# Setup path of the layer kernel: load semaphores for the norm weights and the turn in which TensorE computes the second and third adaLN products

A Trainium2 kernel in raw Bass, reviewed for correctness before it was run.

## The reference

~~~python
import numpy as np
import jax
import jax.numpy as jnp
def _softmax(x, axis=-1):
    return jax.nn.softmax(x, axis=axis)
def _gelu(x):
    return jax.nn.gelu(x, approximate=True)
def _silu(x):
    return jax.nn.silu(x)
def _sigmoid(x):
    return jax.nn.sigmoid(x)
def _layernorm(x, axis=-1, eps=1e-05):
    m = jnp.mean(x, axis=axis, keepdims=True)
    v = jnp.var(x, axis=axis, keepdims=True)
    return (x - m) / jnp.sqrt(v + eps)
def _scatter_add(tgt, idx, src, axis=0):
    return tgt.at[idx].add(src)
def _segment_sum(src, seg, n):
    return jax.ops.segment_sum(src, seg, n)
kernel_name = 'mk_pixart_seq_d1_seqx_r4_6361f2'
def setup_inputs(seed: int=0):
    np.random.seed(seed)
    _w = jnp.asarray
    def _rec_inputs():
        import jax
        import jax.numpy as jnp
        _rk = jax.random.key(seed)
        x = -0.0002928 + 1 * jax.random.normal(jax.random.fold_in(_rk, 1), (32, 256, 256), jnp.float32)
        _lenS = 256 - jax.random.randint(jax.random.fold_in(_rk, 7), (32,), 0, max(1, 256 // 4) + 1, jnp.int32)
        _lenS2 = 77 - jax.random.randint(jax.random.fold_in(_rk, 8), (32,), 0, max(1, 77 // 4) + 1, jnp.int32)
        cond_1024 = 0.000887014 + 1.03683 * jax.random.normal(jax.random.fold_in(_rk, 11), (32, 256), jnp.float32)
        _ctx_1024P = jax.random.normal(jax.random.fold_in(_rk, 12), (32, 16, 256), jnp.float32)
        _ctx_1024c = jax.random.dirichlet(jax.random.fold_in(_rk, 512), 0.3 * jnp.ones((16,), jnp.float32), (32, 77))
        _ctx_1024t = jnp.einsum('bsk,bkd->bsd', _ctx_1024c, _ctx_1024P)
        _ctx_1024t = _ctx_1024t * jax.lax.rsqrt(jnp.mean(jnp.square(_ctx_1024t)) + 1e-12) * 0.953939
        ctx_1024 = 0.00086875 + 0.999764 * (_ctx_1024t + 0.3 * jax.random.normal(jax.random.fold_in(_rk, 612), (32, 77, 256), jnp.float32))
        return (x, cond_1024, ctx_1024)
    x, cond_1024, ctx_1024 = _rec_inputs()
    def _L0_xcond_setup():
        import jax, jax.numpy as jnp
        import numpy as np
        import math
        D_MODEL = 256
        N_HEADS = 16
        HEAD_DIM = D_MODEL // N_HEADS
        D_FF = 1024
        EPS = 1e-05
        ROPE_BASE = 10000.0
        def _rope(t):
            L, Dh = (t.shape[1], t.shape[-1])
            half = Dh // 2
            inv_freq = 1.0 / ROPE_BASE ** (jnp.arange(half, dtype=t.dtype) / half)
            ang = jnp.arange(L, dtype=t.dtype)[:, None] * inv_freq[None, :]
            cos = jnp.cos(ang)[None, :, None, :]
            sin = jnp.sin(ang)[None, :, None, :]
            t1, t2 = (t[..., :half], t[..., half:])
            return jnp.concatenate([t1 * cos - t2 * sin, t2 * cos + t1 * sin], axis=-1)
        def _adaln(x, emb, w, b):
            e = emb[:, 0, :]
            gb = e @ w.T + b
            gamma, beta = jnp.split(gb, 2, axis=-1)
            mu = x.mean(-1, keepdims=True)
            var = x.var(-1, keepdims=True)
            xn = (x - mu) * jax.lax.rsqrt(var + EPS)
            return xn * (1.0 + gamma[:, None, :]) + beta[:, None, :]
        def _attn(q, k, v):
            scale = 1.0 / math.sqrt(HEAD_DIM)
            scores = jnp.einsum('bqhd,bkhd->bhqk', q, k) * scale
            w = jax.nn.softmax(scores, axis=-1)
            out = jnp.einsum('bhqk,bkhd->bqhd', w, v)
            B, Lq = (out.shape[0], out.shape[1])
            return out.reshape(B, Lq, D_MODEL)
        key = jax.random.key(seed)
        ks = jax.random.split(key, 24)
        s = 0.02
        inp = {'x': jax.random.normal(ks[0], (2, 512, D_MODEL), jnp.float32), 'noise_emb': jax.random.normal(ks[1], (2, 1, D_MODEL), jnp.float32), 'context': jax.random.normal(ks[2], (2, 256, D_MODEL), jnp.float32), 'ln1_w': jax.random.normal(ks[3], (2 * D_MODEL, D_MODEL), jnp.float32) * s, 'ln1_b': jax.random.normal(ks[4], (2 * D_MODEL,), jnp.float32) * s, 'ln2_w': jax.random.normal(ks[5], (2 * D_MODEL, D_MODEL), jnp.float32) * s, 'ln2_b': jax.random.normal(ks[6], (2 * D_MODEL,), jnp.float32) * s, 'ln3_w': jax.random.normal(ks[7], (2 * D_MODEL, D_MODEL), jnp.float32) * s, 'ln3_b': jax.random.normal(ks[8], (2 * D_MODEL,), jnp.float32) * s, 'qkv_w': jax.random.normal(ks[9], (3 * D_MODEL, D_MODEL), jnp.float32) * s, 'sa_out_w': jax.random.normal(ks[10], (D_MODEL, D_MODEL), jnp.float32) * s, 'q_w': jax.random.normal(ks[11], (D_MODEL, D_MODEL), jnp.float32) * s, 'k_w': jax.random.normal(ks[12], (D_MODEL, D_MODEL), jnp.float32) * s, 'v_w': jax.random.normal(ks[13], (D_MODEL, D_MODEL), jnp.float32) * s, 'ca_out_w': jax.random.normal(ks[14], (D_MODEL, D_MODEL), jnp.float32) * s, 'ffn_w1': jax.random.normal(ks[15], (D_FF, D_MODEL), jnp.float32) * s, 'ffn_b1': jax.random.normal(ks[16], (D_FF,), jnp.float32) * s, 'ffn_w2': jax.random.normal(ks[17], (D_MODEL, D_FF), jnp.float32) * s, 'ffn_b2': jax.random.normal(ks[18], (D_MODEL,), jnp.float32) * s}
        return inp
    _L0_xcond_all = _L0_xcond_setup()
    _L0_xcond_in = {k: v for k, v in _L0_xcond_all.items() if k in ('ln1_w', 'ln1_b', 'ln2_w', 'ln2_b', 'ln3_w', 'ln3_b', 'qkv_w', 'sa_out_w', 'q_w', 'k_w', 'v_w', 'ca_out_w', 'ffn_w1', 'ffn_b1', 'ffn_w2', 'ffn_b2')}
    del _L0_xcond_all
    return {'x': x, 'cond_1024': cond_1024, 'ctx_1024': ctx_1024, 'L0_xcond_ln1_w': _L0_xcond_in['ln1_w'], 'L0_xcond_ln1_b': _L0_xcond_in['ln1_b'], 'L0_xcond_ln2_w': _L0_xcond_in['ln2_w'], 'L0_xcond_ln2_b': _L0_xcond_in['ln2_b'], 'L0_xcond_ln3_w': _L0_xcond_in['ln3_w'], 'L0_xcond_ln3_b': _L0_xcond_in['ln3_b'], 'L0_xcond_qkv_w': _L0_xcond_in['qkv_w'], 'L0_xcond_sa_out_w': _L0_xcond_in['sa_out_w'], 'L0_xcond_q_w': _L0_xcond_in['q_w'], 'L0_xcond_k_w': _L0_xcond_in['k_w'], 'L0_xcond_v_w': _L0_xcond_in['v_w'], 'L0_xcond_ca_out_w': _L0_xcond_in['ca_out_w'], 'L0_xcond_ffn_w1': _L0_xcond_in['ffn_w1'], 'L0_xcond_ffn_b1': _L0_xcond_in['ffn_b1'], 'L0_xcond_ffn_w2': _L0_xcond_in['ffn_w2'], 'L0_xcond_ffn_b2': _L0_xcond_in['ffn_b2']}
def reference(x, cond_1024, ctx_1024, L0_xcond_ln1_w, L0_xcond_ln1_b, L0_xcond_ln2_w, L0_xcond_ln2_b, L0_xcond_ln3_w, L0_xcond_ln3_b, L0_xcond_qkv_w, L0_xcond_sa_out_w, L0_xcond_q_w, L0_xcond_k_w, L0_xcond_v_w, L0_xcond_ca_out_w, L0_xcond_ffn_w1, L0_xcond_ffn_b1, L0_xcond_ffn_w2, L0_xcond_ffn_b2):
    import jax
    import jax.numpy as jnp
    def _L0_xcond_ref(x, noise_emb, context, ln1_w, ln1_b, ln2_w, ln2_b, ln3_w, ln3_b, qkv_w, sa_out_w, q_w, k_w, v_w, ca_out_w, ffn_w1, ffn_b1, ffn_w2, ffn_b2):
        import jax, jax.numpy as jnp
        import numpy as np
        import math
        D_MODEL = 256
        N_HEADS = 16
        HEAD_DIM = D_MODEL // N_HEADS
        D_FF = 1024
        EPS = 1e-05
        ROPE_BASE = 10000.0
        def _rope(t):
            L, Dh = (t.shape[1], t.shape[-1])
            half = Dh // 2
            inv_freq = 1.0 / ROPE_BASE ** (jnp.arange(half, dtype=t.dtype) / half)
            ang = jnp.arange(L, dtype=t.dtype)[:, None] * inv_freq[None, :]
            cos = jnp.cos(ang)[None, :, None, :]
            sin = jnp.sin(ang)[None, :, None, :]
            t1, t2 = (t[..., :half], t[..., half:])
            return jnp.concatenate([t1 * cos - t2 * sin, t2 * cos + t1 * sin], axis=-1)
        def _adaln(x, emb, w, b):
            e = emb[:, 0, :]
            gb = e @ w.T + b
            gamma, beta = jnp.split(gb, 2, axis=-1)
            mu = x.mean(-1, keepdims=True)
            var = x.var(-1, keepdims=True)
            xn = (x - mu) * jax.lax.rsqrt(var + EPS)
            return xn * (1.0 + gamma[:, None, :]) + beta[:, None, :]
        def _attn(q, k, v):
            scale = 1.0 / math.sqrt(HEAD_DIM)
            scores = jnp.einsum('bqhd,bkhd->bhqk', q, k) * scale
            w = jax.nn.softmax(scores, axis=-1)
            out = jnp.einsum('bhqk,bkhd->bqhd', w, v)
            B, Lq = (out.shape[0], out.shape[1])
            return out.reshape(B, Lq, D_MODEL)
        B, L, D = x.shape
        L_ctx = context.shape[1]
        res = x
        xn = _adaln(x, noise_emb, ln1_w, ln1_b)
        qkv = xn @ qkv_w.T
        q, k, v = jnp.split(qkv, 3, axis=-1)
        q = _rope(q.reshape(B, L, N_HEADS, HEAD_DIM))
        k = _rope(k.reshape(B, L, N_HEADS, HEAD_DIM))
        v = v.reshape(B, L, N_HEADS, HEAD_DIM)
        sa = _attn(q, k, v) @ sa_out_w.T
        x = res + sa
        res = x
        xn = _adaln(x, noise_emb, ln2_w, ln2_b)
        q = _rope((xn @ q_w.T).reshape(B, L, N_HEADS, HEAD_DIM))
        k = _rope((context @ k_w.T).reshape(B, L_ctx, N_HEADS, HEAD_DIM))
        v = (context @ v_w.T).reshape(B, L_ctx, N_HEADS, HEAD_DIM)
        ca = _attn(q, k, v) @ ca_out_w.T
        x = res + ca
        res = x
        xn = _adaln(x, noise_emb, ln3_w, ln3_b)
        h = jax.nn.gelu(xn @ ffn_w1.T + ffn_b1, approximate=False)
        x = res + (h @ ffn_w2.T + ffn_b2)
        return x
    x = _L0_xcond_ref(x, cond_1024[:, None, :], ctx_1024, L0_xcond_ln1_w, L0_xcond_ln1_b, L0_xcond_ln2_w, L0_xcond_ln2_b, L0_xcond_ln3_w, L0_xcond_ln3_b, L0_xcond_qkv_w, L0_xcond_sa_out_w, L0_xcond_q_w, L0_xcond_k_w, L0_xcond_v_w, L0_xcond_ca_out_w, L0_xcond_ffn_w1, L0_xcond_ffn_b1, L0_xcond_ffn_w2, L0_xcond_ffn_b2)
    return x
_drawn_inputs = setup_inputs
def setup_inputs(seed=0):
    import zlib
    import numpy as np
    out = dict(_drawn_inputs(seed))
    spreads = {}
    factors = {'L0_xcond_ln1_b': 29.496,
     'L0_xcond_ln2_w': 8.0,
     'L0_xcond_ln2_b': 8.0,
     'L0_xcond_ln3_b': 8.0,
     'L0_xcond_q_w': 8.0,
     'L0_xcond_k_w': 8.0,
     'L0_xcond_ffn_b1': 7.608,
     'L0_xcond_ffn_b2': 2.889}
    for name, (base, spread) in spreads.items():
        noise = np.random.default_rng([zlib.crc32(name.encode()), seed]).standard_normal(out[name].shape)
        drawn = base * np.exp(spread * noise) if base else spread * noise
        out[name] = jnp.asarray(drawn.astype(out[name].dtype))
    for name, factor in factors.items():
        out[name] = (out[name] * factor).astype(out[name].dtype)
    return out
~~~

## The kernel before

This version passed the check below.

Parts that the change does not touch are left out, as marked.

~~~python
from contextlib import ExitStack
import concourse.bass as bass
from concourse import mybir
B, L, D, H, DH, DFF, LC = 32, 256, 256, 16, 16, 1024, 77
P = 128
NT = L // P
NC = D // P
NF = DFF // P
NPAIR = H // 2
SROW = P // 2
NS = 3 * DH
NSM = NS + 2
VW = 32
GRP = P // VW
NG = H // GRP
LCE = LC + LC % 2
EPS = 1e-5
SCALE = 1.0 / DH ** 0.5
A_STACKS = NPAIR
B_STACKS = NPAIR // 2 + 2
A_MAX, B_MAX = NT * NPAIR, NT * NPAIR // 2
A_EXP, B_EXP = H, H // 2
NSLOT = 8
PHASE = {"L": 2, "N": 1, "A": 0, "B": -1, "T": -2, "F": -3}
FIRST_LOOP, END_LOOP = 4, B - 2
# ... lines 26 to 60 left out
def of_batch(step):
# ... lines 62 to 64 left out
    return run
def run_turns(eng, reuses, body, setup=None, first=-2):
    def peeled(t):
        body(*(Batch(None, t + off) if 0 <= t + off < B else None for off in PHASE.values()))
    for t in range(first, FIRST_LOOP):
        if setup and t in setup:
            setup[t]()
        peeled(t)
    with eng.Fori(FIRST_LOOP, END_LOOP) as i:
        for r in reuses:
            r.turn_before(Batch(i, 0))
        body(*(Batch(i, off) for off in PHASE.values()))
    for r in reuses:
        r.turn_before(Batch(None, END_LOOP))
    for t in range(END_LOOP, B + 3):
        peeled(t)
def layer_kernel(nc, x, ctx, cond_t, rope, wqkv, wsa, wq, wkv, wca, w1, w2, lnw, lnb, b1, b2, out):
    f32, f32r = mybir.dt.float32, mybir.dt.float32r
    ALU, ACT, AX = mybir.AluOpType, mybir.ActivationFunctionType, mybir.AxisListType
    x_d = x.rearrange("b (t p) d -> b p t d", p=P)
    out_d = out.rearrange("b (t p) d -> b p t d", p=P)
    with ExitStack() as es:
        def sb(name, shape, dt=f32):
            return es.enter_context(nc.sbuf_tensor(name, shape, dt))
        def sem(name):
            return es.enter_context(nc.semaphore(name))
        def event(name, per, inc=1):
            return Event(sem(name), per, inc, HELD)
        sources = [("qkv", NC * 3 * D, wqkv), ("sa", NC * D, wsa), ("q", NC * D, wq), ("kv", NC * 2 * D, wkv),
                   ("w1", NC * DFF, w1), ("w2", NF * D, w2), ("ca", NC * D, wca)]
        names, total = {}, 0
        for n, cols, src in sources:
            names[n] = (total, cols, src)
            total += cols
        w_hi, w_lo = sb("w_hi", [P, total], f32r), sb("w_lo", [P, total], f32r)
        def weight(name, chunks):
            a, cols, _ = names[name]
            return (w_hi[:, a:a + cols].rearrange("p (c n) -> p c n", c=chunks),
                    w_lo[:, a:a + cols].rearrange("p (c n) -> p c n", c=chunks))
        ident, ident_r = sb("ident", [P, P]), sb("ident_r", [P, P], f32r)
        rope_t = sb("rope_t", [P, NT, 3, 8])
        gb = sb("gb", [P, 3, 4, B])
        lnb_t = sb("lnb_t", [P, 12])
        b1_t, b2_t = sb("b1_t", [P, NF]), sb("b2_t", [P, D])
        minus_half = sb("minus_half", [P, NT])
        fence = {s: sb(f"fence_{s}", [P, 1]) for s in "ABC"}
        act_fence = sb("act_fence", [P, 1])
        pool_fence = sb("pool_fence", [P, 32])
        cond_s = sb("cond_s", [P, NC, B])
        x_in, xa, xt, xc = (sb(n, [P, NT, D]) for n in ("x_in", "xa", "xt", "xc"))
        ctx_in = sb("ctx_in", [LC, D])
        xn = {"A": sb("xn_A", [P, NT, D]), "B": sb("xn_BC", [P, NT, D])}
        xn["C"] = xn["B"]
        stats = {s: sb(f"stats_{s}", [P, NT, 6]) for s in "ABC"}
        mv = {s: sb(f"mv_{s}", [P, NT, 2]) for s in "ABC"}
        ve = {s: sb(f"ve_{s}", [P, NT]) for s in "ABC"}
        rstd = {s: sb(f"rstd_{s}", [P, NT]) for s in "ABC"}
        t_f = sb("t_f", [P, NC, L])
        t_hi = {s: sb(f"t_hi_{s}", [P, NC, L], f32r) for s in "ABC"}
        t_lo = {s: sb(f"t_lo_{s}", [P, NC, L], f32r) for s in "ABC"}
        c_hi, c_lo = sb("c_hi", [P, NC, LC], f32r), sb("c_lo", [P, NC, LC], f32r)
        rot_c = sb("rot_c", [P, NT, 2 * D])
        rot_s = sb("rot_s", [P, 2 * D])
        rk_c, rk_s = sb("rk_c", [LC, D]), sb("rk_s", [LC, D])
        q_nat = sb("q_nat", [P, NT, H, SROW], f32r)
        k_nat = sb("k_nat", [P, NT, H, SROW], f32r)
        q_st = {s: sb(f"q_st_{s}", [P, NPAIR, L], f32r) for s in "AB"}
        k_st_a = sb("k_st_a", [P, NPAIR, L], f32r)
        k_st_b = sb("k_st_b", [P, NPAIR, 2, P], f32r)
        v_a = sb("v_a", [P, NT, H, VW])
        v_b = sb("v_b", [LC, H, VW])
        mx = {s: sb(f"mx_{s}", [P, NT, H]) for s in "AB"}
        nm = {s: sb(f"nm_{s}", [P, NT, 2, 2, NPAIR], f32r) for s in "AB"}
        m_rows_t = sb("m_rows_t", [4 * H, L], f32r)
        m_t = {"A": m_rows_t[0:2 * H, :], "B": m_rows_t[2 * H:4 * H, :]}
        probs = sb("probs", [P, NSLOT, 2 * L])
        o_st = sb("o_st", [P, 2, 2 * L])
        rden = sb("rden", [P, NT, H])
        o_n = sb("o_n", [P, NT, D])
        o_hi, o_lo = sb("o_hi", [P, NC, L], f32r), sb("o_lo", [P, NC, L], f32r)
        h_f = sb("h_f", [P, 2, 2 * L])
        h_hi, h_lo = sb("h_hi", [P, NF, L], f32r), sb("h_lo", [P, NF, L], f32r)
        psum = {}
        for name in ("gen", "maxs", "exps", "pvs"):
            pair = es.enter_context(nc.psum_tensor(name, [P, 2 * 512], f32))
            psum[name, 0], psum[name, 1] = pair[:, 0:512], pair[:, 512:1024]
        ld_first, ld_qkv, ld_w1, ld_rest = (sem(n) for n in ("ld_first", "ld_qkv", "ld_w1", "ld_rest"))
        w_hi_ready, w_lo_ready, w2_lo_ready = sem("w_hi_ready"), sem("w_lo_ready"), sem("w2_lo_ready")
        pool_zeroed, const_ready = sem("pool_zeroed"), sem("const_ready")
        gb_product, gb_ready = sem("gb_product"), sem("gb_ready")
        HELD = (w_hi_ready, 1)
        x_loaded, ctx_loaded, out_stored = (event(n, 1, 16) for n in ("x_loaded", "ctx_loaded", "out_stored"))
        xa_loaded, xt_copied, xc_made = event("xa_loaded", 1, 16), event("xt_copied", 1), event("xc_made", 1)
        def per_layer(what, stages, per, inc=1):
            return {s: event(f"{s}_{what}", per[s] if isinstance(per, dict) else per, inc) for s in stages}
        stat_done, mv_done, var_done = (per_layer(n, "ABC", k) for n, k in (("stat", NT), ("mv", NT), ("var", 1)))
        rstd_done, xn_done, ln_t = (per_layer(n, "ABC", k) for n, k in (("rstd", 1), ("xn", NT), ("lnT", 1)))
        t_done, thi_done, tlo_done = (per_layer(n, "ABC", k) for n, k in (("t", NC), ("thi", 1), ("tlo", 1)))
        ctx_t, ctx_hi, ctx_lo = event("ctx_t", 1), event("ctx_hi", 1), event("ctx_lo", 1)
        a_proj, b_kv, b_q = event("a_proj", NT + 1), event("b_kv", 1), event("b_q", 1)
        v_ready = per_layer("v", "AB", 1)
        TILES = {"A": NT, "B": NT + 1}
        cos_done, sin_done = (per_layer(n, "AB", TILES) for n in ("cos", "sin"))
        rot_done = per_layer("rot", "AB", {s: 2 * n for s, n in TILES.items()})
        PIECES = {"A": 2 * NT, "B": NT + 1}
        nhi_done = per_layer("nhi", "AB", PIECES)
        nlo_done = per_layer("nlo", "AB", PIECES)
        STACKS, MAXES, EXPS = ({"A": a, "B": b} for a, b in ((A_STACKS, B_STACKS), (A_MAX, B_MAX), (A_EXP, B_EXP)))
        st_t = per_layer("stT", "AB", STACKS)
        qst_done = per_layer("qst", "AB", NPAIR // 2)
        kst_done = per_layer("kst", "AB", NPAIR // 2)
        score, mx_done = per_layer("score", "AB", MAXES), per_layer("mx", "AB", MAXES)
        nmhi_done, nm_done = per_layer("nmhi", "AB", NT), per_layer("nm", "AB", NT)
        m_tr, m_copied, m_rows = (per_layer(n, "AB", 1) for n in ("mT", "mcopy", "mrows"))
        m_rows = {s: Event(e.sem, 2, 16, HELD) for s, e in m_rows.items()}
        shifted, p_done = per_layer("shifted", "AB", EXPS), per_layer("p", "AB", EXPS)
        pv, o_copied = per_layer("pv", "AB", NG), per_layer("ocopy", "AB", 2)
        o_nat, rden_done, on_done = (per_layer(n, "AB", NT) for n in ("onat", "rden", "on"))
        o_tr, ohi_done, olo_done = (per_layer(n, "AB", 1) for n in ("oT", "ohi", "olo"))
        proj_out = per_layer("proj", "ABC", 1)
        res_done = per_layer("res", "ABC", 1)
        table_loaded = event("table_loaded", 2)
        f1, gelu_done = event("f1", NF // 2), event("gelu", NF)
        hhi_done, hlo_done = event("hhi", NF // 2), event("hlo", NF // 2)
        bank_uses = [("Fout", ("gen", 0), res_done["C"], 1),
                     ("BlnT", ("gen", 1), t_done["B"], NC),
                     ("NlnT", ("gen", 1), t_done["A"], NC),
                     ("Bkv", ("gen", 1), v_ready["B"], 1)]
        for k in range(NPAIR // 2):
            bank_uses += [(f"Aqst{k}", ("exps", 0), qst_done["A"], k + 1),
                          (f"Akst{k}", ("exps", 1), kst_done["A"], k + 1)]
        bank_uses += [(f"Ascore{k}", ("maxs", k % 2), mx_done["A"], k + 1) for k in range(A_MAX)]
        bank_uses += [(f"Tshift{k}", ("exps", k % 2), p_done["B"], k + 1) for k in range(B_EXP)]
        bank_uses += [(f"Tpv{k}", ("pvs", k), o_copied["B"], k + 1) for k in range(2)]
        bank_uses += [("AmT", ("maxs", 0), m_copied["A"], 1),
                      ("Ton0", ("exps", 0), on_done["B"], 1), ("Ton1", ("exps", 1), on_done["B"], 2),
                      ("Bq", ("pvs", 0), sin_done["B"], NT + 1),
                      ("ToT", ("maxs", 1), olo_done["B"], 1),
                      ("Tout", ("maxs", 0), res_done["B"], 1)]
        bank_uses += [(f"Ashift{k}", ("exps", k % 2), p_done["A"], k + 1) for k in range(A_EXP)]
        bank_uses += [("Apv0", ("pvs", 0), o_copied["A"], 1)]
        bank_uses += [("Nqk0", ("gen", 1), sin_done["A"], 1)]
        b_stack_banks = (("gen", 0), ("pvs", 1))
        bank_uses += [(f"Bkst{k}", b_stack_banks[k % 2], kst_done["B"], 2 * k + 2) for k in range(2)]
        bank_uses += [(f"Bqst{k}", b_stack_banks[k % 2], qst_done["B"], k + 1) for k in range(NPAIR // 2)]
        bank_uses += [(f"Bscore{k}", ("maxs", k % 2), mx_done["B"], k + 1) for k in range(B_MAX)]
        bank_uses += [("Apv1", ("pvs", 1), o_copied["A"], 2),
                      ("TlnT", ("gen", 0), t_done["C"], NC),
                      ("Nqk1", ("gen", 0), sin_done["A"], 2),
                      ("BmT", ("maxs", 0), m_copied["B"], 1)]
        bank_uses += [(f"Tf{k}", ("maxs", 1 - k % 2), gelu_done, 2 * k + 2) for k in range(NF // 2)]
        bank_uses += [("Aon0", ("exps", 0), on_done["A"], 1), ("Aon1", ("exps", 1), on_done["A"], 2),
                      ("AoT", ("exps", 0), olo_done["A"], 1),
                      ("Aout", ("exps", 1), res_done["A"], 1),
                      ("Nv", ("gen", 1), v_ready["A"], 1),
                      ("ActxT", ("gen", 0), ctx_lo, 1)]
        bank_of = {name: where for name, where, _, _ in bank_uses}
        def bank(name):
            return psum[bank_of[name]]
        def halves(t):
            return t[:].rearrange("p c n -> p (c n)")
        flat_probs = probs[:].rearrange("p a b -> p (a b)")
        after_qkv = names["qkv"][1]
        stage = {"qkv": flat_probs[:, 0:after_qkv], "w1": flat_probs[:, after_qkv:after_qkv + names["w1"][1]],
                 "q": flat_probs[:, 0:names["q"][1]], "kv": flat_probs[:, names["q"][1]:after_qkv],
                 "w2": flat_probs[:, after_qkv:after_qkv + names["w2"][1]], "sa": halves(xt), "ca": halves(o_n)}
        def lnw_stage(k):
            return (rot_c, o_st, h_f)[k][:].rearrange("p a b -> p (a b)").rearrange("p (c n) -> p c n", c=NC)
        def columns(name):
            a, cols, _ = names[name]
            return slice(a, a + cols)
        gb_bank = psum["pvs", 1]
        block = es.enter_context(nc.Block())
        @block.sync
        def _(sp):
            def load(dst, src, signal):
                sp.dma_start(dst, src).then_inc(signal, 16)
            def load_weight(name, signal):
                _, cols, src = names[name]
                load(stage[name].rearrange("p (c n) -> p c n", c=src.shape[0] // P),
                     src.rearrange("(c p) n -> p c n", p=P), signal)
            def load_norm_weight(k, signal):
                load(lnw_stage(k), lnw[k].rearrange("(c p) n -> p c n", p=P), signal)
            load(cond_s[:], cond_t.rearrange("(c p) b -> p c b", p=P), ld_first)
            load_norm_weight(0, ld_first)
            load(lnb_t[:], lnb, ld_first)
            load(rope_t[:].rearrange("p t k d -> p t (k d)"), rope.rearrange("(t p) n -> p t n", p=P), ld_first)
            load_weight("qkv", ld_qkv)
            load(x_in[:], x_d[0], x_loaded.sem)
            load_norm_weight(1, ld_rest)
            load_norm_weight(2, ld_rest)
            load(b1_t[:], b1, ld_rest)
            load(b2_t[:], b2[None, :].to_broadcast([P, D]), ld_rest)
            load_weight("sa", ld_rest)
            load_weight("ca", ld_rest)
            load_weight("w1", ld_w1)
            sp.wait_ge(w_lo_ready, 1)
            load_weight("q", ld_rest)
            load_weight("kv", ld_rest)
            sp.wait_ge(w_lo_ready, 2)
            load_weight("w2", ld_rest)
            @of_batch
            def max_rows(bt, s):
                sp.wait_ge(*m_copied[s].at(bt))
                for par in range(2):
                    row, r0 = SROW * par + NS, 2 * par * NPAIR
                    sp.dma_start(q_st[s][row:row + 2, :, :].bitcast(f32),
                                 m_t[s][r0:r0 + 2 * NPAIR, :].bitcast(f32)).then_inc(m_rows[s].sem, 16)
            @of_batch
            def load_input(bt):
                sp.wait_ge(*xn_done["A"].at(bt + -1))
                sp.dma_start(x_in[:], x_d[bt.times(1)]).then_inc(x_loaded.sem, 16)
            @of_batch
            def store(bt):
                sp.wait_ge(*res_done["C"].at(bt))
                sp.dma_start(out_d[bt.times(1)], xc[:]).then_inc(out_stored.sem, 16)
            @of_batch
            def load_batch(bt):
                sp.wait_ge(*ctx_t.at(bt + -1))
                sp.dma_start(ctx_in[:], ctx[bt.times(1)]).then_inc(ctx_loaded.sem, 16)
                sp.wait_ge(*xt_copied.at(bt + -1))
                sp.dma_start(xa[:], x_d[bt.times(1)]).then_inc(xa_loaded.sem, 16)
            def body(L_, N, A, B_, T, F):
                load_input(L_)
                max_rows(A, "A")
                store(F)
                load_batch(A)
                max_rows(B_, "B")
            run_turns(sp, [], body, first=-1)
            sp.wait_ge(out_stored.sem, 16 * B)
        @block.gpsimd
        def _(pool):
            g = nc.gpsimd
            v_a_ht = v_a[:].rearrange("p t h w -> p (t h) w")
            k_nat_ht = k_nat[:].rearrange("p t h w -> p (t h) w")
            g.memset(ident[:], 0.0).then_inc(pool_zeroed, 1)
            g.memset(minus_half[:], -0.5).then_inc(const_ready, 1)
            g.memset(v_a_ht[:, :, DH:VW], 0.0).then_inc(pool_zeroed, 1)
            g.memset(v_b[:, :, DH:VW], 0.0).then_inc(pool_zeroed, 1)
            g.memset(q_nat[:].bitcast(f32), 0.0).then_inc(pool_zeroed, 1)
            g.memset(k_nat[:].bitcast(f32), 0.0).then_inc(pool_zeroed, 1)
            g.memset(k_st_b[:].bitcast(f32), 0.0).then_inc(pool_zeroed, 1)
            pool.wait_ge(pool_zeroed, 6)
# ... lines 308 to 313 left out
            g.tensor_copy(ident_r[:], ident[:]).then_inc(const_ready, 1)
            def finish_setup():
                pool.wait_ge(w_hi_ready, 3)
                g.tensor_tensor(w_lo[:, columns("w2")], stage["w2"], w_hi[:, columns("w2")].bitcast(f32),
# ... lines 318 to 336 left out
            def gelu_low(bt, k):
# ... lines 338 to 340 left out
                g.tensor_tensor(h_lo[:, 2 * k:2 * k + 2, :], h_f[:, k % 2, :].rearrange("p (c n) -> p c n", c=2),
                                h_hi[:, 2 * k:2 * k + 2, :].bitcast(f32), ALU.subtract).then_inc(hlo_done.sem, 1)
            def body(L_, N, A, B_, T, F):
                power(T, "C")
                power(L_, "A")
# ... lines 346 to 351 left out
                gelu_low(T, 3)
            run_turns(pool, [], body, {0: finish_setup})
        @block.scalar
        def _(act):
# ... lines 356 to 454 left out
            def gelu(bt, k):
                act.wait_ge(*f1.at(bt, k + 1))
                act.wait_ge(*h_use.before(f"T{k}", bt))
                for j in range(2):
                    s_.activation(h_f[:, k % 2, j * L:(j + 1) * L], bank(f"Tf{k}")[:, j * L:(j + 1) * L],
                                  ACT.Gelu, bias=b1_t[:, 2 * k + j:2 * k + j + 1]).then_inc(gelu_done.sem, 1)
            def finish_setup():
                act.wait_ge(gb_ready, 12)
                act.wait_ge(w_lo_ready, len(names) - 1)
                act.wait_ge(w2_lo_ready, 1)
            act.wait_ge(gb_ready, 4)
            act.wait_ge(const_ready, 5)
            def body(L_, N, A, B_, T, F):
                stacks_self(A, 0)
                stacks_self(A, 1)
# ... lines 470 to 478 left out
                exps(T, "T", "B", 4, LC)
                exps(T, "T", "B", 5, LC)
                outputs(T, "T", "B", 0)
                exps(T, "T", "B", 6, LC)
                exps(T, "T", "B", 7, LC)
                outputs(T, "T", "B", 1)
                max_rows(A, "A")
                stack_high_cross(B_, 0)
                values_cross(B_)
                stack_high_cross(B_, 1)
                output_high(T, "T", "B")
                stack_high_cross(B_, 2)
                for h in range(A_EXP):
                    exps(A, "A", "A", h, P)
                    if 6 <= h < 10:
                        stack_q_cross(B_, h - 6)
                    if h == 11:
                        outputs(A, "A", "A", 0)
                    if h == 12:
                        modulate(T, "T", "C")
                load_table(T, 1, ACT.Gelu)
                outputs(A, "A", "A", 1)
                max_rows(B_, "B")
                gelu(T, 0)
                stacks_high_self(N, 0)
                gelu(T, 1)
                output_high(A, "A", "A")
                stacks_high_self(N, 1)
                gelu(T, 2)
                values_self(N)
                context_high(A)
                gelu(T, 3)
            run_turns(act, [t_use, p_use, o_use, oh_use, h_use, nat_use], body, {0: finish_setup})
        @block.vector
        def _(dve):
            v = nc.vector
            def high_half(name, ready):
                v.tensor_copy(w_hi[:, columns(name)], stage[name]).then_inc(w_hi_ready, 1)
                dve.wait_ge(w_hi_ready, ready)
            def low_half(name):
                v.tensor_tensor(w_lo[:, columns(name)], stage[name], w_hi[:, columns(name)].bitcast(f32),
                                ALU.subtract).then_inc(w_lo_ready, 1)
            def gamma_beta(norms, products):
                dve.wait_ge(gb_product, products)
                for m in (4 * k + j for k in norms for j in range(4)):
                    v.tensor_scalar(gb[:, m // 4, m % 4, :], gb_bank[:, m * B:(m + 1) * B], lnb_t[:, m:m + 1],
                                    1.0 if m % 4 < NC else 0.0, ALU.add, ALU.add).then_inc(gb_ready, 1)
            def convert_w1():
                dve.wait_ge(ld_w1, 16)
                high_half("w1", 2)
                low_half("w1")
            def finish_setup():
                dve.wait_ge(ld_rest, 16 * 9)
                high_half("w2", 3)
                gamma_beta((1, 2), 2)
                for k, name in enumerate(("sa", "q", "kv", "ca")):
                    high_half(name, k + 4)
                    low_half(name)
                dve.wait_ge(gb_ready, 12)
            gamma_beta((0,), 1)
            dve.wait_ge(ld_qkv, 16)
            high_half("qkv", 1)
            low_half("qkv")
            dve.wait_ge(gb_ready, 4)
            rot_use = Reuse(HELD, [("B0", 0, nlo_done["B"], 2), ("B1", 1, nlo_done["B"], 3),
                                   ("N0", 0, nlo_done["A"], 2), ("N1", 1, nlo_done["A"], 4)])
            rots_use = Reuse(HELD, [("B0", 0, rot_done["B"], 4), ("B1", 0, rot_done["B"], 6),
                                    ("N0", 0, rot_done["A"], 2), ("N1", 0, rot_done["A"], 4)])
            on_use = Reuse(HELD, [("T", 0, o_tr["B"], 1), ("A", 0, o_tr["A"], 1)])
            ol_use = Reuse(HELD, [("T", 0, proj_out["B"], 1), ("A", 0, proj_out["A"], 1)])
            xn_use = Reuse(HELD, [("L", 0, ln_t["A"], 1), ("T", 1, ln_t["C"], 1), ("A", 1, ln_t["B"], 1)])
            nat_use = Reuse(HELD, [("B", 0, st_t["B"], B_STACKS), ("N", 0, st_t["A"], A_STACKS)])
            norm_used = {"A": a_proj, "B": b_q, "C": f1}
            @of_batch
            def split_norm(bt, s):
                dve.wait_ge(*t_done[s].at(bt))
                dve.wait_ge(*norm_used[s].at(bt + -1))
                v.tensor_copy(t_hi[s][:], t_f[:]).then_inc(thi_done[s].sem, 1)
                dve.wait_ge(*thi_done[s].at(bt))
                v.tensor_tensor(t_lo[s][:], t_f[:], t_hi[s][:].bitcast(f32), ALU.subtract)\
                    .then_inc(tlo_done[s].sem, 1)
            @of_batch
            def context_low(bt):
                dve.wait_ge(*ctx_hi.at(bt))
                dve.wait_ge(*b_kv.at(bt + -1))
                v.tensor_tensor(halves(c_lo), bank("ActxT")[:, 0:NC * LC], halves(c_hi).bitcast(f32), ALU.subtract)\
                    .then_inc(ctx_lo.sem, 1)
            def rotation(s, bt, k, src, cos_out, sin_out, t, rows):
                n = src.shape[-1] // DH
                cosv = rope_t[0:rows, t, None, 0:1, :].to_broadcast([rows, n, 2, 8])
                sinv = rope_t[0:rows, t, None, 1:3, :].to_broadcast([rows, n, 2, 8])
                sv = src.rearrange("p (h s d) -> p h s d", s=2, d=8)
                cv = cos_out.rearrange("p (h s d) -> p h s d", s=2, d=8)
                ov = sin_out.rearrange("p (h s d) -> p h s d", s=2, d=8)
                v.tensor_tensor(cv, sv, cosv, ALU.mult).then_inc(cos_done[s].sem, 1)
                v.tensor_tensor(ov, sv, sinv, ALU.mult).then_inc(sin_done[s].sem, 1)
                dve.wait_ge(*sin_done[s].at(bt, k + 1))
                for half in range(2):
                    v.tensor_tensor(cv[:, :, half, :], cv[:, :, half, :], ov[:, :, 1 - half, :], ALU.add)\
                        .then_inc(rot_done[s].sem, 1)
            @of_batch
            def rotate_self(bt, t):
                dve.wait_ge(*a_proj.at(bt, t + 1))
                dve.wait_ge(*rot_use.before(f"N{t}", bt))
                dve.wait_ge(*rots_use.before(f"N{t}", bt))
# ... lines 584 to 693 left out
            def gelu_high(bt, k):
# ... lines 695 to 697 left out
                v.tensor_copy(h_hi[:, 2 * k:2 * k + 2, :],
                              h_f[:, k % 2, :].rearrange("p (c n) -> p c n", c=2)).then_inc(hhi_done.sem, 1)
            def body(L_, N, A, B_, T, F):
                for k in range(A_MAX):
                    maxima_self(A, k)
# ... lines 703 to 747 left out
                gelu_high(T, 3)
            run_turns(dve, [rot_use, rots_use, on_use, ol_use, xn_use, nat_use], body,
                      {-1: convert_w1, 0: finish_setup})
        @block.tensor
        def _(pe):
            mm, tr = nc.tensor.matmul, nc.tensor.transpose
            wqkv_, wsa_, wq_, wkv_, wca_, w1_ = (weight(n, NC) for n in ("qkv", "sa", "q", "kv", "ca", "w1"))
            w2_ = weight("w2", NF)
            bank_use = Reuse(HELD, bank_uses)
            def fill(name, bt):
                pe.wait_ge(*bank_use.before(name, bt))
                return bank(name)
            def split_product(out_, terms):
# ... lines 761 to 902 left out
            @of_batch
            def output_natural(bt, phase, s):
                pe.wait_ge(*o_copied[s].at(bt))
                for t in range(NT):
                    o = fill(f"{phase}on{t}", bt)
                    for g_ in range(NG):
                        last = tr(o[:, g_ * P:(g_ + 1) * P],
                                  o_st[:, g_ // 2, (g_ % 2) * L + t * P:(g_ % 2) * L + (t + 1) * P], ident[:])
                    last.then_inc(o_nat[s].sem, 1)
            @of_batch
            def output_transpose(bt, phase, s):
                pe.wait_ge(*on_done[s].at(bt))
                o = fill(phase + "oT", bt)
                for c in range(NC):
                    for t in range(NT):
                        last = tr(o[:, c * L + t * P:c * L + (t + 1) * P], o_n[:, t, c * P:(c + 1) * P], ident[:])
                last.then_inc(o_tr[s].sem, 1)
            @of_batch
            def output_product(bt, phase, s):
                pe.wait_ge(*olo_done[s].at(bt))
                o = fill(phase + "out", bt)
                by_tiles(o, o_hi, o_lo, wsa_ if s == "A" else wca_, slice(0, D)).then_inc(proj_out[s].sem, 1)
            @of_batch
            def hidden(bt, k):
                if k == 0:
                    pe.wait_ge(*tlo_done["C"].at(bt))
                o = fill(f"Tf{k}", bt)
                for j in range(2):
                    f = slice((2 * k + j) * P, (2 * k + j + 1) * P)
                    last = split_product(o[:, j * L:(j + 1) * L],
                                         [(w_[:, c, f], x_[:, c, :]) for c in range(NC)
                                          for w_, x_ in ((w1_[0], t_hi["C"]), (w1_[0], t_lo["C"]),
                                                         (w1_[1], t_hi["C"]))])
                last.then_inc(f1.sem, 1)
            @of_batch
            def feed_forward_out(bt, part):
                o = fill("Fout", bt) if part == 0 else bank("Fout")
                per_tile = A_MAX // NT
                t, f = part // per_tile, part % per_tile
                if t == 0 and f % 2 == 0:
                    pe.wait_ge(*hlo_done.at(bt, f // 2 + 1))
                for n, (h_, w_) in enumerate(((h_hi, w2_[0]), (h_lo, w2_[0]), (h_hi, w2_[1]))):
                    last = mm(o[:, t * D:(t + 1) * D], h_[:, f, t * P:(t + 1) * P], w_[:, f, :],
                              start=(f == 0 and n == 0), stop=(f == NF - 1 and n == 2))
                if part == A_MAX - 1:
                    last.then_inc(proj_out["C"].sem, 1)
            def gamma_beta(norms):
                for m in (4 * k + j for k in norms for j in range(4)):
                    for c in range(NC):
                        last = mm(gb_bank[:, m * B:(m + 1) * B], lnw_stage(m // 4)[:, c, (m % 4) * P:(m % 4 + 1) * P],
                                  cond_s[:, c, :], start=(c == 0), stop=(c == NC - 1))
                last.then_inc(gb_product, 1)
            def finish_setup():
                pe.wait_ge(ld_rest, 16 * 9)
                gamma_beta((1, 2))
                pe.wait_ge(gb_ready, 12)
                pe.wait_ge(w_lo_ready, len(names) - 1)
                pe.wait_ge(w2_lo_ready, 1)
            pe.wait_ge(ld_first, 16 * 4)
            gamma_beta((0,))
            pe.wait_ge(gb_ready, 4)
            pe.wait_ge(const_ready, 5)
            pe.wait_ge(w_lo_ready, 1)
            def body(L_, N, A, B_, T, F):
                stacks_self(A, 0)
                feed_forward_out(F, 0)
                feed_forward_out(F, 1)
                feed_forward_out(F, 2)
                stacks_self(A, 1)
                for k in range(A_MAX):
                    scores_self(A, k)
                    if k % 2 == 1 and k < 15:
                        feed_forward_out(F, k // 2 + 3)
                    if k == 1:
                        stacks_self(A, 2)
                        norm_transpose(B_, "B", "B")
                    if k == 3:
                        stacks_self(A, 3)
                    if 5 <= k < 5 + B_EXP:
                        shifted_cross(T, k - 5)
                    if k == 9:
                        norm_transpose(N, "N", "A")
                    if k >= 8 and k % 2 == 0:
                        weighted(T, "T", "B", (k - 8) // 2)
                    if k == 15:
                        project_context(B_)
                feed_forward_out(F, 10)
                max_transpose(A, "A")
                output_natural(T, "T", "B")
                project_q(B_)
                output_transpose(T, "T", "B")
                for part in range(11, 14):
                    feed_forward_out(F, part)
                for h in range(A_EXP):
                    shifted_self(A, h)
                    if h == 1:
                        feed_forward_out(F, 14)
                        feed_forward_out(F, 15)
                        project_qk(N, 0)
                    if h == 2:
                        output_product(T, "T", "B")
                    if h % GRP == 1 and h > GRP:
                        weighted(A, "A", "A", h // GRP - 1)
                    if h == 4:
                        stacks_cross_k(B_, 0)
                        stacks_cross_k(B_, 1)
                    if 6 <= h < 10:
                        stacks_cross_q(B_, h - 6)
                    if 10 <= h < 14:
                        scores_cross(B_, 2 * (h - 10))
                        scores_cross(B_, 2 * (h - 10) + 1)
                    if h == 10:
                        norm_transpose(T, "T", "C")
                    if h == 15:
                        project_qk(N, 1)
                weighted(A, "A", "A", NG - 1)
                max_transpose(B_, "B")
                hidden(T, 0)
                output_natural(A, "A", "A")
                hidden(T, 1)
                output_transpose(A, "A", "A")
                project_v(N)
                context_transpose(A)
                hidden(T, 2)
                output_product(A, "A", "A")
                hidden(T, 3)
            run_turns(pe, [bank_use], body, {0: finish_setup})
_OUT = ((B, L, D), "float32")
def kernel(**inputs):
    import numpy as np
    import concourse.bacc as bacc
    from concourse.bass_utils import run_bass_kernel_spmd
    f = {k: np.asarray(v) for k, v in inputs.items()}
    w = {k[len("L0_xcond_"):]: v for k, v in f.items() if k.startswith("L0_xcond_")}
    half = DH // 2
    inv_freq = (np.float32(1.0) / np.float32(10000.0) ** (np.arange(half, dtype=np.float32) / np.float32(half)))
    ang = np.arange(L, dtype=np.float32)[:, None] * inv_freq.astype(np.float32)[None, :]
    rope = np.concatenate([np.cos(ang), np.sin(ang), -np.sin(ang)], axis=1).astype(np.float32)
    arrays = {
        "x": f["x"], "ctx": f["ctx_1024"], "cond_t": f["cond_1024"].T, "rope": rope,
        "wqkv": w["qkv_w"].T, "wsa": w["sa_out_w"].T, "wq": w["q_w"].T,
        "wkv": np.concatenate([w["k_w"].T, w["v_w"].T], axis=1), "wca": w["ca_out_w"].T,
        "w1": w["ffn_w1"].T, "w2": w["ffn_w2"].T,
        "lnw": np.stack([w[f"ln{k}_w"].T for k in (1, 2, 3)]),
        "lnb": np.concatenate([w[f"ln{k}_b"].reshape(4, P).T for k in (1, 2, 3)], axis=1),
        "b1": w["ffn_b1"].reshape(NF, P).T, "b2": w["ffn_b2"],
    }
    nc = bacc.Bacc("TRN2", target_bir_lowering=False, num_devices=1)
    host, args = {}, []
    for name, a in arrays.items():
        a = np.ascontiguousarray(a)
        host[f"in_{name}"] = a
        args.append(nc.dram_tensor(f"in_{name}", a.shape, mybir.dt.from_np(a.dtype), kind="ExternalInput").ap())
    args.append(nc.dram_tensor("out_x", _OUT[0], mybir.dt.float32, kind="ExternalOutput").ap())
    layer_kernel(nc, *args)
    r = run_bass_kernel_spmd(nc, [host], core_ids=[0])
    return r.results[0]["out_x"]
~~~

## The change

The weights of the second and third norm get a load semaphore of their own, `ld_norms`, so TensorE no longer waits for every remaining weight before it multiplies them with the conditioning. TensorE computes these gamma/beta products in the setup of turn -1, and the setup of turn 0 keeps only its waits. VectorE still turns the products into `gb` in its own turn 0 setup, where they should by then be ready.

~~~diff
--- before.py
+++ after.py
@@ -147,9 +147,9 @@
         psum = {}
         for name in ("gen", "maxs", "exps", "pvs"):
             pair = es.enter_context(nc.psum_tensor(name, [P, 2 * 512], f32))
             psum[name, 0], psum[name, 1] = pair[:, 0:512], pair[:, 512:1024]
-        ld_first, ld_qkv, ld_w1, ld_rest = (sem(n) for n in ("ld_first", "ld_qkv", "ld_w1", "ld_rest"))
+        ld_first, ld_qkv, ld_norms, ld_w1, ld_rest = (sem(f"ld_{n}") for n in ("first", "qkv", "norms", "w1", "rest"))
         w_hi_ready, w_lo_ready, w2_lo_ready = sem("w_hi_ready"), sem("w_lo_ready"), sem("w2_lo_ready")
         pool_zeroed, const_ready = sem("pool_zeroed"), sem("const_ready")
         gb_product, gb_ready = sem("gb_product"), sem("gb_ready")
         HELD = (w_hi_ready, 1)
@@ -250,10 +250,10 @@
             load(lnb_t[:], lnb, ld_first)
             load(rope_t[:].rearrange("p t k d -> p t (k d)"), rope.rearrange("(t p) n -> p t n", p=P), ld_first)
             load_weight("qkv", ld_qkv)
             load(x_in[:], x_d[0], x_loaded.sem)
-            load_norm_weight(1, ld_rest)
-            load_norm_weight(2, ld_rest)
+            load_norm_weight(1, ld_norms)
+            load_norm_weight(2, ld_norms)
             load(b1_t[:], b1, ld_rest)
             load(b2_t[:], b2[None, :].to_broadcast([P, D]), ld_rest)
             load_weight("sa", ld_rest)
             load_weight("ca", ld_rest)
@@ -527,9 +527,9 @@
                 dve.wait_ge(ld_w1, 16)
                 high_half("w1", 2)
                 low_half("w1")
             def finish_setup():
-                dve.wait_ge(ld_rest, 16 * 9)
+                dve.wait_ge(ld_rest, 16 * 7)
                 high_half("w2", 3)
                 gamma_beta((1, 2), 2)
                 for k, name in enumerate(("sa", "q", "kv", "ca")):
                     high_half(name, k + 4)
@@ -951,11 +951,13 @@
                     for c in range(NC):
                         last = mm(gb_bank[:, m * B:(m + 1) * B], lnw_stage(m // 4)[:, c, (m % 4) * P:(m % 4 + 1) * P],
                                   cond_s[:, c, :], start=(c == 0), stop=(c == NC - 1))
                 last.then_inc(gb_product, 1)
+            def other_norms():
+                pe.wait_ge(ld_norms, 16 * 2)
+                gamma_beta((1, 2))
             def finish_setup():
-                pe.wait_ge(ld_rest, 16 * 9)
-                gamma_beta((1, 2))
+                pe.wait_ge(ld_rest, 16 * 7)
                 pe.wait_ge(gb_ready, 12)
                 pe.wait_ge(w_lo_ready, len(names) - 1)
                 pe.wait_ge(w2_lo_ready, 1)
             pe.wait_ge(ld_first, 16 * 4)
@@ -1025,9 +1027,9 @@
                 context_transpose(A)
                 hidden(T, 2)
                 output_product(A, "A", "A")
                 hidden(T, 3)
-            run_turns(pe, [bank_use], body, {0: finish_setup})
+            run_turns(pe, [bank_use], body, {-1: other_norms, 0: finish_setup})
 _OUT = ((B, L, D), "float32")
 def kernel(**inputs):
     import numpy as np
     import concourse.bacc as bacc
~~~

## The check

The check is the build for the chip, then a run in the instruction-level simulator with its race detector on. The run must end, and the outputs must be finite and agree with the reference within bounds. The ways it can end:

A. it passes
B. a data race: two accesses to the same memory (SBUF, PSUM or DRAM) that nothing orders, a PSUM bank conflict among them
C. a semaphore race: a wait that different increments can meet, or an increment or clear that is not ordered with a wait and can change what the wait sees
D. deadlock or hang: instructions wait on each other for ever, whether the build finds the cycle, the simulator stops, or the run times out
E. NaN or inf turns up in an output or on the way
F. wrong values: finite, but they differ from the reference by more than the check allows
G. a read of memory that was never written or still holds another tile's data, or an access out of bounds
H. the build refuses the kernel: no space, an operand or instruction that the hardware rules do not allow, or a check of the builder such as low-precision accumulation
I. the chip stops the program with an error

## The review, before the run

**Load counts.** `ld_norms` receives `load_norm_weight(1, ld_norms)` and `load_norm_weight(2, ld_norms)`, which is 32, and PE waits for `16 * 2`. `ld_rest` keeps b1, b2, sa, ca, q, kv and w2. That is seven loads, or 112, and both shown waits are now `16 * 7`. Each wait asks for the full total, so no subset of DMAs can meet it early. A forgotten `16 * 9` in an omitted line would hang. The shown setup of Pool starts from `w_hi_ready` 3, and that of ACT from `gb_ready` 12, so neither needs `ld_rest`.

**Deadlock.** SP issues both norm loads before its first wait, `sp.wait_ge(w_lo_ready, 1)`, so `other_norms` depends only on DMA. In turn 0 PE waits for the seven loads. q and kv need `w_lo_ready` 1 (qkv, in the DVE preamble). w2 needs `w_lo_ready` 2 (`convert_w1`, DVE turn -1). Neither depends on anything PE now does later than before.

**The PSUM bank, `gb_bank = psum["pvs", 1]`.** This place deserves the least trust, because the results now stay there through a whole turn.
- The first group fills columns 0–127 and DVE reads them. PE passes `pe.wait_ge(gb_ready, 4)` before `run_turns`, so those four reads are over before the second group writes columns 128–383. There is no bank conflict with the reader.
- In turn -2 the phases give L=0 and all others None, so the PE body is empty. In turn -1 only L=1 and N=0 exist. The N entries use `NlnT`, `Nqk0` and `Nv` on `("gen", 1)` and `Nqk1` on `("gen", 0)`. The pvs 1 users are `Tpv1`, `Bkst1`, the odd `Bqst` and `Apv1`, all None in that turn.
- A `start` in another bank does not clear bits here, and no matmul overwrites the stored products.
- The first later user of pvs 1 is in the turn 0 body or after, behind `pe.wait_ge(gb_ready, 12)`. DVE has then finished reading.
- Within the group each m runs c=0 with start and c=1 with stop, back to back. No two accumulation groups are open at once in the bank.

**Product semaphore.** PE makes increment 1 in the preamble and increment 2 in turn -1. The second follows `gb_ready` 4, which DVE raises after its wait for `gb_product` 1, so the two increments cannot be confused. The wait for 2 in the DVE turn 0 setup is met by turn -1 work and does not depend on PE's turn 0.

**Staging buffers.** Norms 1 and 2 are staged in `o_st` and `h_f`, 1024 fp32 per partition each, which is exactly NC × 512. PE reads them after `ld_norms` 32.
- Their next writers are ACT's `outputs` and `gelu`, for phases A and T, from turn 0 on. They come after ACT's `wait_ge(gb_ready, 12)`, which follows `gb_product` 2 and hence both the DMA writes and the PE reads.
- The old code read the same buffers later, so no earlier writer can exist that the new order would expose.
- `rot_c` holds norm 0 only. PE has read it before `gb_product` 1, ahead of any rotation.

**DVE without the direct norm wait.** Between `ld_rest` 112 and `gb_product` 2 it runs only `high_half("w2", 3)`, which touches the w2 staging. It never reads `o_st` or `h_f` there. `cond_s` and `lnb_t` are covered by `ld_first` 64 and the chain through `gb_product`.

**b1, b2 and low halves.** `b1_t` and `b2_t` stay on `ld_rest`. ACT is covered through `gb_ready` 12 and Pool through `w_hi_ready` 3, both raised by DVE after that wait.

**Build.** One more semaphore gives roughly 115 by count, below the 256 on the core, of which some are reserved. The names are unique. Setup key -1 lies inside `range(-2, 4)`, and `gamma_beta` is defined before `other_norms`.

**Numerics.** The operands, the order within each sum and the dtype are the same, so the values should be identical.

Chances: A 94%, B 1.5%, C 1%, D 1.5%, E 0.3%, F 0.7%, G 0.4%, H 0.5%, I 0.1%.

Forecast: A

## The result

The version passed the check.

## Which parts matter

Each of these was run through the same check:

- the change without its part at lines 531 to 531 (from `dve.wait_ge(ld_rest, 16 * 9)`) of the kernel before: deadlocked ("DeadlockException: Deadlock detected! / simulate(): machine quiescent with 7 timeline(s) still parked — deadlock: /   core 0 I-1969: parked on SemWait { wait: SyncWait { sync_type: semaphore, id: 104, ant_name: Some("ld_rest"), wait_mode: sem_ge_imm, wait_value: Some(144), wait_reg: None }, receive_overhead_ns: 7 }")

## Why

The change passed, and one run with a part left out shows one thing it depends on.

**Load totals.** SP's preamble now gives `ld_norms` two loads, which is 32, and `ld_rest` seven loads (b1, b2, sa, ca, q, kv, w2), which is 112. Both printed waits on `ld_rest` ask for `16 * 7`, and PE waits for `16 * 2` on `ld_norms`. Each wait asks for the full total, so no subset of the loads can meet it.

The slip that was run is DVE's old line kept, `dve.wait_ge(ld_rest, 16 * 9)`. In code order the holder comes first: SP's seven loads, the last of them behind `sp.wait_ge(w_lo_ready, 2)`. DVE meets that in turn -1 with `convert_w1`. The waiter is DVE's turn 0 setup. No printed line adds to `ld_rest` after 112, so DVE waits for ever. The tool reports `ld_rest` parked with `wait_value: Some(144)`. PE's printed wait asks for 112 in that version, so among the printed lines only DVE's asks for 144. The same slip on PE was not run. By the same count it would also park.

**The product bank.** The products in `gb_bank = psum["pvs", 1]` have no entry in `bank_uses`, so the reuse table does not protect them. Three things do:
- The second group writes columns 128 to 383 only after PE has passed `pe.wait_ge(gb_ready, 4)`. By then DVE's four reads of columns 0 to 127 are over.
- The products then lie there through turn -1. Of the phases that PE's body uses, only N has a batch in that turn, and the N entries use `("gen", 1)` and `("gen", 0)`.
- Of the pvs 1 entries in `bank_uses`, the first to run is `Apv1` in turn 0. It stands behind `pe.wait_ge(gb_ready, 12)` in PE's own program order, and DVE has read everything by then.

Each new `start` clears the written-bits of the whole bank but not the data, as the Trainium skill's page on PSUM states. The group of the previous m is already complete, so its sums survive. Had the products been moved to a turn whose body uses pvs 1 before the `gb_ready` 12 wait, later matmuls could have overwritten them. That was not run.

**The product count.** `gb_product` goes to 1 in PE's preamble and to 2 in turn -1. The second increment follows `gb_ready` 4, and DVE raises that only after its own wait for 1. DVE's wait for 2 in turn 0 therefore means the second group.

**The staging buffers.** Norms 1 and 2 lie in `o_st` and `h_f`. PE reads them after `ld_norms` 32. ACT's setup of turn 0 waits `act.wait_ge(gb_ready, 12)`, which follows `gb_product` 2 and so PE's reads. The printed ACT calls of `outputs` (its body is left out) and `gelu` have batches only from turn 0 on. Had the two loads stayed on `ld_rest` with PE waiting for 32 there, increments of other loads among the nine could have met the wait. That was not run.

**What is not settled.** Whether PE still needs its `ld_rest` wait was not run; PE's waits on the low halves may already cover it. Nothing shows whether the earlier products save time. Lines left out, the bodies of `Reuse` and `outputs` among them, were not checked by reading. They are covered only by the passing run.

## On a chip

The pass leaves open the real landing times of the loads and the time gained or lost, since no chip run is shown. The waits do not lean on load order: each asks for the full count, which is what the Trainium skill's DMA page says means that all data has landed. That the stored products outlive later `start` flags in the same bank rests on the PSUM rule cited under Why.

## The review in hindsight

The forecast was right. The step that decided it was the count under "Load counts": 32 on `ld_norms`, 112 on `ld_rest`, and each printed wait equal to its total. Its remark that "A forgotten `16 * 9` in an omitted line would hang" describes the kind of failure that the run with DVE's part left out then produced, there at a printed line.

The other useful step was to name the PSUM bank as the place of least trust and to list which batches exist in turns -2 and -1. That closed the risk of products lying in pvs 1 for a whole turn by code order and not by timing. The passing run agrees with it, though no run in which pvs 1 is used while the products lie there tests that argument by itself.

The review does not ask whether PE's `ld_rest` wait is still needed. That has no bearing on the result.

## What to carry to other kernels

When loads move from one semaphore to another, recount the total of both and look up every engine's wait on the old one. A single wait left at the old, larger total parks for ever if nothing else adds to the semaphore, as the run with VectorE's wait unchanged shows. When a PSUM result is produced a turn earlier, list which batches exist in the turns it now spans, and find the wait that stands between its last read and the next matmul into that bank.
